# A change to a kernel

A Trainium2 kernel in Tile for eight cores. Each change is traced through the code before it is run; then its result is given, and at the end why.

## The inputs

From the reference program:

~~~python
kernel_name = 'mk_prb_d1_jaxref_r8_962966'
~~~

The reference program's inputs, by name, type and shape, before any split over the cores:

~~~text
L0_attn_h_t: bfloat16 [4, 1024, 128]
L0_attn_W_DQ: bfloat16 [128, 32]
L0_attn_b_DQ: bfloat16 [32]
L0_attn_W_UQ: bfloat16 [32, 1024]
L0_attn_b_UQ: bfloat16 [1024]
L0_attn_W_DKV: bfloat16 [128, 32]
L0_attn_b_DKV: bfloat16 [32]
L0_attn_W_UK: bfloat16 [32, 1024]
L0_attn_b_UK: bfloat16 [1024]
L0_attn_W_UV: bfloat16 [32, 1024]
L0_attn_b_UV: bfloat16 [1024]
L0_attn_W_QR: bfloat16 [32, 256]
L0_attn_b_QR: bfloat16 [256]
L0_attn_W_KR: bfloat16 [128, 32]
L0_attn_b_KR: bfloat16 [32]
L0_attn_W_O: bfloat16 [1024, 128]
L0_attn_b_O: bfloat16 [128]
L0_ffn_gate_w: bfloat16 [128, 8]
L0_ffn_w1: bfloat16 [8, 128, 512]
L0_ffn_b1: bfloat16 [8, 512]
L0_ffn_w2: bfloat16 [8, 512, 128]
L0_ffn_b2: bfloat16 [8, 128]
~~~

## The kernel

This version passes the check below.

~~~python
import concourse.bass as bass
import concourse.tile as tile
from concourse import mybir
from concourse.masks import make_identity
F32 = mybir.dt.float32
BF = mybir.dt.bfloat16
FP16 = mybir.dt.float16
AF = mybir.ActivationFunctionType
ALU = mybir.AluOpType
AX = mybir.AxisListType
EN = mybir.EngineType
NH = 8
MSC = 64.0
DMAX = 3
BIG = 3.0e38
class Task:
    def __init__(self, name, eng, dur, deps, fn, kind, mode, prio, after, release, lag):
        self.name, self.eng, self.dur, self.deps, self.fn = name, eng, dur, deps, fn
        self.kind, self.mode, self.prio, self.after, self.release, self.lag = kind, mode, prio, after, release, lag
        self.end = None
        self.slot = None
class Sched:
    LAT = {"PE": 200.0, "ACT": 190.0, "DVE": 190.0, "POOL": 190.0, "SP": 0.0}
    def __init__(self):
        self.tasks = []
    def add(self, name, eng, dur, deps, fn, kind=None, mode=None, prio=0, after=0.0, release=None, lag=0.0):
        t = Task(name, eng, float(dur), list(deps), fn, kind, mode, prio, after, release, lag)
        self.tasks.append(t)
        return t
    def ready_at(self, t):
        r = t.after
        for d in t.deps:
            if d.end is None:
                return None
            lat = 0.0 if d.eng == t.eng == "PE" else (60.0 if d.eng == t.eng else self.LAT[d.eng])
            r = max(r, d.end + lat + t.lag)
        return r
    def run(self):
        free = {"PE": 0.0, "ACT": 800.0, "DVE": 3000.0, "POOL": 1500.0, "SP": 0.0}
        slots = [100.0, 800.0, 2600.0, 1500.0, 3200.0]
        held = 0
        frees = []
        mode = 128
        todo = list(self.tasks)
        now = 0.0
        while todo:
            best = None
            nxt = [v for v in free.values() if v > now] + [v for v in slots if v is not None and v > now]
            for eng in ("PE", "ACT", "DVE", "POOL", "SP"):
                if free[eng] > now:
                    continue
                c = []
                for t in todo:
                    if t.eng != eng:
                        continue
                    r = self.ready_at(t)
                    if r is None:
                        continue
                    if r > now:
                        nxt.append(r)
                        continue
                    c.append((t, r))
                if eng == "PE":
                    c = self.pick_pe(c, slots, held, now, mode, free)
                else:
                    c.sort(key=lambda x: (x[0].prio, x[1]))
                if c:
                    best = c[0][0]
                    break
            if best is None:
                now = min(v for v in nxt if v > now)
                continue
            t = best
            d = t.dur
            if t.eng == "PE":
                if t.mode is None:
                    t.mode = 128
                if t.mode != mode:
                    d += 109
                    mode = t.mode
                if t.kind != "c":
                    t.slot = t.want
                    for i in t.slot:
                        slots[i] = None
                    t.fn(t.slot[0])
                else:
                    t.fn(None)
            elif t.fn:
                t.fn()
            t.end = now + d
            free[t.eng] = t.end
            if t.release:
                for i in t.release.slot:
                    slots[i] = t.end + 190
            todo.remove(t)
    def pick_pe(self, c, slots, held, now, mode, free):
        ok = [v is not None and v <= now for v in slots]
        nd = sum(1 for t, r in c if t.kind == "d")
        nm = sum(1 for t, r in c if t.kind == "m")
        out = []
        for t, r in c:
            if t.kind == "c":
                out.append(((0.7, t.prio, r), t, r))
                continue
            if t.kind == "a":
                w = [i for i in (0, 1) if ok[i]][:1]
                cls = 0
            elif t.kind == "s":
                w = [2] if ok[2] else ([3, 4] if ok[3] and ok[4] and nd < DMAX and nm == 0 else [])
                cls = 1
            else:
                w = [i for i in (3, 4) if ok[i]][:1]
                cls = 2 if t.kind == "d" else (0.5 if now - r > 1000 else 1.5)
            if w:
                t.want = w
                out.append(((cls, t.prio, r), t, r))
        out.sort(key=lambda x: x[0])
        return [(x[1], x[2]) for x in out]
def input_shard_spec():
    return {"L0_attn_h_t": (("core_a", "core_b"), None, None)}
def kernel(tc, ins, outs):
    nc = tc.nc
    with (
        tc.sbuf_pool(name="cst", bufs=1) as cst,
        tc.sbuf_pool(name="wrk", bufs=1) as wrk,
        tc.psum_pool(name="ps", bufs=1) as ps,
        tc.manual_schedule(engines={EN.PE, EN.Activation, EN.DVE, EN.Pool, EN.SP}),
    ):
        body(tc, nc, ins, outs[0], cst, wrk, ps)
def body(tc, nc, ins, out, cst, wrk, ps):
    x = ins["L0_attn_h_t"]
    W = {k[8:]: v for k, v in ins.items() if k.startswith("L0_attn_") and k != "L0_attn_h_t"}
    G = {k[7:]: v for k, v in ins.items() if k.startswith("L0_ffn_")}
    def row(v):
        return v[:].rearrange("(o n) -> o n", o=1)
    def slot(i, dt=F32):
        return ps.tile([128, 2, 512 if dt == F32 else 1024], dt, name=f"slot{i}", tag=f"slot{i}", bufs=1)
    def one(i, dt=F32):
        return ps.tile([128, 512 if dt == F32 else 1024], dt, name=f"one{i}", tag=f"one{i}", bufs=1)
    nc.scalar.preload_act_table(AF.Sqrt)
    xa = cst.tile([128, 8, 128], BF, name="xa")
    uqk = cst.tile([65, 1024], BF, name="uqk")
    wk = cst.tile([128, 64], BF, name="wk")
    wqr = cst.tile([33, 256], BF, name="wqr")
    wdq = cst.tile([128, 128], BF, name="wdq")
    cqbb = cst.tile([128, 1], BF, name="cqbb")
    gw = cst.tile([128, 8], BF, name="gw")
    w1 = cst.tile([128, 8, 512], BF, name="w1")
    w2 = cst.tile([128, 8, 4, 128], BF, name="w2")
    b1r = cst.tile([8, 512], BF, name="b1r")
    b2c = cst.tile([33, 128], FP16, name="b2c")
    b2r = cst.tile([8, 128], BF, name="b2r")
    uv = cst.tile([32, 1024], BF, name="uv")
    wo = cst.tile([128, 8, 128], BF, name="wo")
    buvr = cst.tile([8, 128], BF, name="buvr")
    bdkv = cst.tile([128, 1], BF, name="bdkv")
    bo = cst.tile([1, 128], BF, name="bo")
    idb = cst.tile([128, 128], BF, name="idb")
    idh = cst.tile([128, 128], FP16, name="idh")
    idm = cst.tile([128, 128], BF, name="idm")
    nc.gpsimd.dma_start(out=uqk[32:33, :], in_=row(W["b_UQ"]))
    make_identity(nc, idb[:])
    nc.gpsimd.memset(cqbb[:], 0.0)
    nc.scalar.dma_start(out=uqk[0:32, :], in_=W["W_UQ"][:, :])
    nc.scalar.dma_start(out=uqk[33:65, :], in_=W["W_UK"][:, :])
    nc.scalar.dma_start(out=wqr[0:32, :], in_=W["W_QR"][:, :])
    nc.scalar.dma_start(out=wdq[:, 0:32], in_=W["W_DQ"][:, :])
    pid = nc.sync.partition_id()
    half = pid % 2
    xf = x[0]
    nc.sync.dma_start(out=xa[:, 0:4, :], in_=xf[bass.ds(half * 512, 512), :].rearrange("(p t) d -> p t d", p=128))
    nc.sync.dma_start(out=wk[:, 0:32], in_=W["W_DKV"][:, :])
    nc.sync.dma_start(out=wk[:, 32:64], in_=W["W_KR"][:, :])
    nc.sync.dma_start(out=xa[:, 4:8, :], in_=xf[bass.ds((1 - half) * 512, 512), :].rearrange("(p t) d -> p t d", p=128))
    nc.gpsimd.dma_start(out=wqr[32:33, :], in_=row(W["b_QR"]))
    nc.gpsimd.dma_start(out=b1r[:], in_=G["b1"][:, :])
    for r in (0, 64):
        nc.gpsimd.dma_start(out=cqbb[r : r + 32, :], in_=W["b_DQ"][:].rearrange("(n o) -> n o", o=1))
    nc.gpsimd.dma_start(out=gw[:], in_=G["gate_w"][:, :])
    for e in (slice(0, 2), slice(2, 5), slice(5, 8)):
        nc.sync.dma_start(out=w1[:, e, :], in_=G["w1"][e].rearrange("e d f -> d e f"))
        nc.sync.dma_start(out=w2[:, e, :, :], in_=G["w2"][e].rearrange("e (p c) d -> p e c d", p=128))
    nc.sync.dma_start(out=uv[:], in_=W["W_UV"][:, :])
    nc.sync.dma_start(out=wo[:], in_=W["W_O"][:, :].rearrange("(h p) d -> p h d", p=128))
    nc.sync.dma_start(out=buvr[:], in_=W["b_UV"][:].rearrange("(h p) -> h p", p=128))
    nc.sync.dma_start(out=b2r[:], in_=G["b2"][:, :])
    nc.sync.dma_start(out=bo[:], in_=row(W["b_O"]))
    for r in range(4):
        nc.sync.dma_start(out=bdkv[32 * r : 32 * r + 32, :], in_=W["b_DKV"][:].rearrange("(n o) -> n o", o=1))
    nc.vector.memset(wdq[:, 32:128], 0.0)
    gts = cst.tile([64, 8, 64], FP16, name="gts")
    nc.vector.memset(gts[:], 0.0)
    combh = cst.tile([128, 4, 33], FP16, name="combh")
    nc.vector.memset(combh[:], 0.0)
    nc.vector.memset(combh[:, :, 32:33], 1.0)
    nc.vector.memset(b2c[:], 0.0)
    nc.vector.tensor_copy(idh[:], idb[:])
    nc.vector.tensor_scalar(idm[:], idb[:], -1.0 / MSC, None, op0=ALU.mult)
    kb = cst.tile([128, 1], F32, name="kb")
    nc.vector.tensor_tensor(kb[:], idb[:, 33:34], idb[:, 97:98], op=ALU.add)
    nc.vector.tensor_scalar(kb[:], kb[:], MSC, None, op0=ALU.mult)
    cqb = cst.tile([128, 1], F32, name="cqb")
    nc.vector.tensor_tensor(cqb[:], idb[:, 32:33], idb[:, 96:97], op=ALU.add)
    mt = cst.tile([128, 16, 128], BF, name="mt")
    nc.vector.memset(mt[:, 0:4, :].rearrange("p a b -> p (a b)"), 0.0)
    cv = cst.tile([128, 8, 33], BF, name="cv")
    eps = cst.tile([128, 1], F32, name="eps")
    nc.vector.memset(eps[:], 1e-5)
    def warm(dst, n):
        for _ in range(n):
            nc.tensor.matmul(dst, lhsT=idb[:], rhs=idb[:], start=True, stop=True, skip_group_check=True)
    xn = cst.tile([128, 8, 128], FP16, name="xn")
    xnT = cst.tile([128, 1024], FP16, name="xnT")
    uqkT = cst.tile([128, 8, 66], BF, name="uqkT")
    wkT = cst.tile([64, 128], BF, name="wkT")
    hk = cst.tile([128, 512], FP16, name="hk")
    b1T = cst.tile([128, 4, 8], F32, name="b1T")
    st6 = cst.tile([128, 8, 6], F32, name="st6")
    mv = cst.tile([128, 8, 2], F32, name="mv")
    rs = cst.tile([128, 8], F32, name="rs")
    nb = cst.tile([128, 8], F32, name="nb")
    def stats(t):
        nc.vector.bn_stats(out=st6[:, t, :], in_=xa[:, t, :])
    def aggr(t):
        nc.vector.bn_aggr(out=mv[:, t, :], in_=st6[:, t, :])
    def std(g):
        q = slice(4 * g, 4 * g + 4)
        nc.scalar.activation(rs[:, q], mv[:, q, 1], AF.Sqrt, bias=eps[:, 0:1])
    def rstd(g):
        q = slice(4 * g, 4 * g + 4)
        nc.vector.reciprocal(rs[:, q], rs[:, q])
    def norm(t):
        nc.vector.tensor_scalar(xn[:, t, :], xa[:, t, :], mv[:, t, 0:1], rs[:, t : t + 1], op0=ALU.subtract, op1=ALU.mult)
    nh = cst.tile([128, 4], F32, name="nh")
    nc.vector.memset(nh[:], -0.5)
    nh = cst.tile([128, 4], F32, name="nh")
    nc.vector.memset(nh[:], -0.5)
    wm = slot(0)
    warm(wm[:, 0, 0:128], 20)
    pt = slot(1, BF)
    for h in range(NH):
        nc.tensor.transpose(pt[:, 0, 66 * h : 66 * h + 65], uqk[0:65, h * 128 : (h + 1) * 128], idb[0:65, 0:65])
    nc.tensor.transpose(pt[0:64, 1, 0:128], wk[:], idb[:])
    warm(wm[:, 0, 0:128], 7)
    ptv = pt[:, 0, 0:528].rearrange("p (h c) -> p h c", h=8)
    nc.scalar.copy(uqkT[:, :, 0:65], ptv[:, :, 0:65])
    nc.scalar.copy(wkT[:], pt[0:64, 1, 0:128])
    nc.gpsimd.tensor_copy(wdq[:, 64:96], wdq[:, 0:32])
    nc.gpsimd.tensor_tensor(cqb[:], cqb[:], cqbb[:], op=ALU.add)
    for t in range(4):
        stats(t)
    for t in range(4):
        aggr(t)
    std(0)
    nc.scalar.preload_act_table(AF.Gelu)
    stats(4)
    stats(5)
    rstd(0)
    gt = slot(2)
    gtv = gt[0:64, 0, 0:272].rearrange("p (h c) -> p h c", h=8)
    for h in range(NH):
        nc.tensor.matmul(gtv[0:32, h, 0:33], lhsT=uqkT[:, h, 33:65], rhs=uqkT[:, h, 0:33], start=True, stop=True, skip_group_check=True)
    for h in range(NH):
        nc.tensor.matmul(gtv[32:64, h, 0:33], lhsT=wqr[0:33, 32 * h : 32 * h + 32], rhs=idb[0:33, 0:33], start=True, stop=True, skip_group_check=True)
    nc.scalar.copy(gts[:, :, 0:33], gtv[:, :, 0:33])
    px = one(0, FP16)
    for t in range(4):
        norm(t)
        nc.tensor.transpose(px[:, t * 128 : (t + 1) * 128], xn[:, t, :], idh[:])
        warm(wm[:, 1, 0:128], 1)
    stats(6)
    nc.vector.tensor_copy(xnT[:, 0:512], px[:, 0:512])
    stats(7)
    pb = slot(1, BF)
    for c in range(4):
        nc.tensor.transpose(pb[:, 1, 256 + 8 * c : 264 + 8 * c], b1r[:, c:512:4], idb[0:8, 0:8])
    nc.scalar.copy(b1T[:].rearrange("p c e -> p (c e)"), pb[:, 1, 256:288])
    hp = slot(2)
    nc.tensor.matmul(hp[:, 1, :], lhsT=wkT[:], rhs=gts[:].rearrange("p h c -> p (h c)"), start=True, stop=True)
    nc.scalar.mul(hk[:], hp[:, 1, :], 1.0 / float(160.0) ** 0.5)
    for t in range(4, 8):
        aggr(t)
    nc.vector.tensor_scalar(rs[:, 4:8], mv[:, 4:8, 1], 1e-5, None, op0=ALU.add)
    nc.gpsimd.tensor_tensor(rs[:, 4:8], rs[:, 4:8], nh[:], op=ALU.pow)
    cq = cst.tile([128, 512], FP16, name="cq")
    kp = cst.tile([128, 4, 1024], FP16, name="kp")
    units = [(st, p) for st in range(4) for p in range(4)]
    pms, qms, pts, ss, us, fin, hts = {}, {}, {}, {}, {}, {}, {}
    def keys_mm(p, i):
        pk = slot(i)
        for g in range(2):
            nc.tensor.matmul(pk[:, g, :], lhsT=hk[:, p * 128 : (p + 1) * 128], rhs=xnT[:, g * 512 : (g + 1) * 512], start=True, stop=True)
        return pk
    def keys_ev(p, pk):
        nc.scalar.activation(kp[:, p, :].rearrange("p (g t) -> p g t", g=2), pk[:], AF.Identity, bias=kb[:, 0:1])
    def s1_mm(k, i):
        st, p = units[k // 2]
        g = k % 2
        if i == 2:
            s = slot(2)
            sv = [s[:, 0, :], s[:, 1, :]]
        else:
            s = [one(0), one(1)]
            sv = [s[0][:], s[1][:]]
        for a in range(2):
            r = slice(64 * a, 64 * a + 64)
            nc.tensor.matmul(sv[a], lhsT=cq[r, st * 128 : (st + 1) * 128], rhs=kp[r, p, g * 512 : (g + 1) * 512], start=True, stop=True)
        return s
    def s1_red(k, s):
        u, g = k // 2, k % 2
        q = u // 2
        if q not in pms:
            pms[q] = (wrk.tile([128, 2, 2, 2], F32, name="pm", tag="pm", bufs=8), [])
        pm, seen = pms[q]
        if isinstance(s, list):
            for a in range(2):
                nc.vector.tensor_reduce(out=pm[:, u % 2, g, a : a + 1], in_=s[a][:], axis=AX.X, op=ALU.max)
        else:
            nc.vector.tensor_reduce(out=pm[:, u % 2, g, :], in_=s[:], axis=AX.X, op=ALU.max)
        seen.append(k)
        if len(seen) == 4:
            nc.vector.tensor_tensor(mt[:, 2 * q : 2 * q + 2, 33:128:64], pm[:, :, 0, :], pm[:, :, 1, :], op=ALU.max)
    def caq_mm(i, m):
        pq = m[:, 0:256].rearrange("p (b s) -> p b s", b=2)
        for b in range(2):
            nc.tensor.matmul(pq[:, b, :], lhsT=mt[:, 2 * i + b, :], rhs=idm[:], start=True, stop=True, skip_group_check=True)
    def caq_ev(i, m):
        pq = m[:, 0:256].rearrange("p (b s) -> p b s", b=2)
        st = i // 2
        qm = wrk.tile([128, 2, 128], FP16, name="qm", tag="qm", bufs=8)
        nc.vector.tensor_tensor(qm[:], pq, cq[:, st * 128 : (st + 1) * 128].unsqueeze(1).to_broadcast([128, 2, 128]), op=ALU.add)
        qms[2 * i], qms[2 * i + 1] = qm[:, 0, :], qm[:, 1, :]
    def up_mm(h, i):
        e = h // 2
        ph = slot(i)
        for b in range(2):
            c = 2 * (h % 2) + b
            nc.tensor.matmul(ph[:, b, :], lhsT=w1[:, e, c:512:4], rhs=xnT[:, 0:512], start=True, stop=True)
        return ph
    def gelu(ph, b, h):
        e, c = h // 2, 2 * (h % 2) + b
        ht = wrk.tile([128, 512], BF, name="ht", tag="ht", bufs=32)
        nc.scalar.activation(ht[:], ph[:, b, :], AF.Gelu, bias=b1T[:, c, e : e + 1])
        hts[e, c] = ht
    lg = cst.tile([128, 4, 8], F32, name="lg")
    top = cst.tile([128, 4, 8], F32, name="top")
    sel = cst.tile([128, 4, 8], F32, name="sel")
    mid = cst.tile([128, 4], F32, name="mid")
    comb = cst.tile([128, 4, 8], F32, name="comb")
    combT = cst.tile([33, 512], FP16, name="combT")
    acc = cst.tile([128, 4, 128], F32, name="acc")
    def down(e, m, ts):
        for t in ts:
            for c in range(4):
                nc.tensor.matmul(m[:, 128 * t : 128 * t + 128], lhsT=hts[e, c][:, t * 128 : (t + 1) * 128], rhs=w2[:, e, c, :], start=(c == 0), stop=(c == 3), skip_group_check=True)
    def down_comb(e, m):
        yw = wrk.tile([128, 4, 128], F32, name="yw", tag="yw", bufs=3)
        nc.vector.tensor_tensor(yw[:], m[:].rearrange("p (t d) -> p t d", t=4), comb[:, :, e].unsqueeze(2).to_broadcast([128, 4, 128]), op=ALU.mult)
        nc.gpsimd.tensor_tensor(acc[:], acc[:], yw[:], op=ALU.add)
    def gate_mm(m):
        pg = m[:, 0:32].rearrange("p (t e) -> p t e", t=4)
        for t in range(4):
            nc.tensor.matmul(pg[:, t, :], lhsT=xnT[:, t * 128 : (t + 1) * 128], rhs=gw[:], start=True, stop=True, skip_group_check=True)
        return lambda: nc.vector.tensor_copy(lg[:], pg)
    def router_a():
        for t in range(4):
            nc.vector.max(out=top[:, t, :], in_=lg[:, t, :])
        nc.vector.tensor_tensor(mid[:], top[:, :, 0], top[:, :, 1], op=ALU.add)
        nc.vector.memset(top[:, :, 2:8], BIG)
        nc.vector.tensor_scalar(mid[:], mid[:], 0.5, None, op0=ALU.mult)
        for t in range(4):
            nc.vector.match_replace(out=sel[:, t, :], in_to_replace=top[:, t, :], in_values=lg[:, t, :], imm_value=-BIG)
        nc.vector.tensor_tensor(comb[:], lg[:], mid[:].unsqueeze(2).to_broadcast([128, 4, 8]), op=ALU.subtract)
    def router_b():
        nc.scalar.activation(comb[:], comb[:], AF.Tanh)
        nc.gpsimd.tensor_scalar(sel[:], sel[:], -BIG, None, op0=ALU.is_equal)
        nc.gpsimd.tensor_scalar(comb[:], comb[:], 0.5, 0.5, op0=ALU.mult, op1=ALU.add)
        nc.gpsimd.tensor_tensor(comb[:], comb[:], sel[:], op=ALU.mult)
        nc.gpsimd.tensor_copy(combh[:, :, 0:8], comb[:])
    def router_T(m):
        pcT = m[0:33, :].bitcast(FP16)[:, 0:512]
        for t in range(4):
            nc.tensor.transpose(pcT[:, t * 128 : (t + 1) * 128], combh[:, t, :], idh[:])
        return lambda: nc.vector.tensor_copy(combT[:], pcT)
    def values(m):
        pv = m[:, 0:256].rearrange("p (t c) -> p t c", t=8)
        for t in range(8):
            nc.tensor.matmul(pv[:, t, :], lhsT=xnT[:, t * 128 : (t + 1) * 128], rhs=wk[:, 0:32], start=True, stop=True, skip_group_check=True)
        return lambda: nc.vector.tensor_copy(cv[:, :, 0:32], pv)
    u0 = slot(0)
    qc = one(1)
    qk = one(0)
    nc.tensor.matmul(u0[:, 0, :], lhsT=w1[:, 0, 0:512:4], rhs=xnT[:, 0:512], start=True, stop=True)
    gelu(u0, 0, 0)
    nc.tensor.matmul(qc[:], lhsT=wdq[:], rhs=xnT[:, 0:512], start=True, stop=True)
    nc.tensor.matmul(qk[:], lhsT=hk[:, 0:128], rhs=xnT[:, 0:512], start=True, stop=True)
    nc.vector.tensor_scalar(cq[:, 0:128], qc[:, 0:128], cqb[:, 0:1], None, op0=ALU.add)
    nc.vector.tensor_scalar(kp[:, 0, 0:512], qk[:], kb[:, 0:1], None, op0=ALU.add)
    u1 = slot(1)
    nc.tensor.matmul(u1[:, 1, :], lhsT=w1[:, 0, 1:512:4], rhs=xnT[:, 0:512], start=True, stop=True)
    gelu(u1, 1, 0)
    px = slot(2, FP16)
    warm(px[:, 1, :].bitcast(F32)[:, 0:128], 10)
    for t in range(4, 8):
        norm(t)
        nc.tensor.transpose(px[:, 0, (t - 4) * 128 : (t - 3) * 128], xn[:, t, :], idh[:])
    nc.vector.tensor_copy(xnT[:, 512:1024], px[:, 0, 0:512])
    nc.vector.tensor_scalar(cq[:, 128:512], qc[:, 128:512], cqb[:, 0:1], None, op0=ALU.add)
    nc.gpsimd.memset(cv[:], 1.0)
    nc.gpsimd.memset(mt[:, 4:16, :].rearrange("p a b -> p (a b)"), 0.0)
    nc.gpsimd.tensor_copy(acc[:], xa[:, 0:4, :])
    uvT = cst.tile([128, 8, 32], BF, name="uvT")
    buvT = cst.tile([128, 8], BF, name="buvT")
    wvo = cst.tile([128, 2, 128], FP16, name="wvo")
    def outw1(m):
        pu = m[:].bitcast(BF)[:, 0:288].rearrange("p (h c) -> p h c", h=9)
        for h in range(NH):
            nc.tensor.transpose(pu[:, h, :], uv[:, h * 128 : (h + 1) * 128], idb[0:32, 0:32])
        nc.tensor.transpose(pu[:, 8, 0:8], buvr[:], idb[0:8, 0:8])
        def ev():
            nc.vector.tensor_copy(uvT[:], pu[:, 0:8, :])
            nc.vector.tensor_copy(buvT[:], pu[:, 8, 0:8])
        return ev
    def outw2(m):
        pvo = m[:, 0:256].rearrange("p (j d) -> p j d", j=2)
        for h in range(NH):
            q = 32 * (h % 4)
            nc.tensor.matmul(pvo[q : q + 32, h // 4, :], lhsT=uvT[:, h, :], rhs=wo[:, h, :], start=True, stop=True, tile_position=(0, q), skip_group_check=True)
        return lambda: nc.vector.tensor_copy(wvo[:], pvo)
    def outw3(m):
        pc = m[0:1, 0:128]
        for h in range(NH):
            nc.tensor.matmul(pc, lhsT=buvT[:, h : h + 1], rhs=wo[:, h, :], start=(h == 0), stop=False)
        for j in range(2):
            nc.tensor.matmul(pc, lhsT=bdkv[:], rhs=wvo[:, j, :], start=False, stop=False)
        nc.tensor.matmul(pc, lhsT=idb[0:1, 0:1], rhs=bo[:], start=False, stop=True)
        nc.gpsimd.tensor_copy(b2c[0:8, :], b2r[:])
        return lambda: nc.vector.tensor_copy(b2c[32:33, :], pc)
    def s2_fill(j, i):
        u, g = j // 2, j % 2
        p = units[u][1]
        s = slot(i)
        for t in range(4):
            for a in range(2):
                r = slice(64 * a, 64 * a + 64)
                k0 = (4 * g + t) * 128
                nc.tensor.matmul(s[:, a, t * 128 : (t + 1) * 128], lhsT=kp[r, p, k0 : k0 + 128], rhs=qms[u][r, :], start=True, stop=True, skip_group_check=True)
        ss[j] = s
    def expo(j):
        u, g = j // 2, j % 2
        if g == 0:
            pts[u] = wrk.tile([128, 2, 1024], BF, name="pT", tag="pT", bufs=5)
        nc.scalar.activation(pts[u][:, :, 512 * g : 512 * g + 512], ss[j][:], AF.Exp)
    def keep_warm(m):
        nc.tensor.matmul(m[:, 128:512], lhsT=idh[:], rhs=xnT[:, 0:384], start=True, stop=True, skip_group_check=True)
    un = {st: cst.tile([128, 8, 32], FP16, name=f"un{st}") for st in range(4)}
    def pv_mm(u, m):
        st, p = units[u]
        po = m[:, 0:66].rearrange("p (a c) -> p a c", a=2)
        for a in range(2):
            for t in range(8):
                nc.tensor.matmul(po[:, a, :], lhsT=pts[u][:, a, t * 128 : (t + 1) * 128], rhs=cv[:, t, :], start=(t == 0), stop=(t == 7), skip_group_check=True)
    def pv_ev(u, m):
        st, p = units[u]
        po = m[:, 0:66].rearrange("p (a c) -> p a c", a=2)
        ri = wrk.tile([128, 2], F32, name="ri", tag="ri", bufs=4)
        nc.vector.reciprocal(ri[:], po[:, :, 32])
        nc.vector.tensor_tensor(un[st][:, 2 * p : 2 * p + 2, :], po[:, :, 0:32], ri[:].unsqueeze(2).to_broadcast([128, 2, 32]), op=ALU.mult)
    ob = [cst.tile([128, 128], BF, name=f"ob{st}") for st in range(4)]
    every = [cst.tile([128, 8, 128], BF, name=f"ev{st}") for st in range(4)]
    of = out[:, :, :].rearrange("b s d -> (b s) d").rearrange("(r p t) d -> p r t d", r=8, p=128)
    def fin2_mm(st, i):
        pT = one(i - 3, FP16)
        for j in range(2):
            nc.tensor.transpose(pT[:, 128 * j : 128 * j + 128], un[st][:, 4 * j : 4 * j + 4, :].rearrange("p h c -> p (h c)"), idh[:])
        return pT
    def fin2_ev(st, pT):
        uT = wrk.tile([128, 2, 128], FP16, name="uT", tag="uT", bufs=2)
        nc.vector.tensor_copy(uT[:].rearrange("p j s -> p (j s)"), pT[:, 0:256])
        fin[st] = uT
    def fin3_mm(st, i):
        pf = one(i - 3)
        for j in range(2):
            nc.tensor.matmul(pf[:, 0:128], lhsT=fin[st][:, j, :], rhs=wvo[:, j, :], start=(j == 0), stop=False)
        nc.tensor.matmul(pf[:, 0:128], lhsT=combT[:, st * 128 : (st + 1) * 128], rhs=b2c[:], start=False, stop=True)
        return pf
    def fin3_ev(st, pf, cc):
        nc.vector.tensor_tensor(ob[st][:], pf[:, 0:128], acc[:, st, :], op=ALU.add)
        cc.remote_dma_broadcast_einops(every[st][:], ob[st][:], remote_sem=cc.sems[st], repeat="R p d -> S p R d")
    def store(st, cc):
        cc.wait_inc(cc.sems[st], 16, acquire=[every[st][:]])
        nc.sync.dma_start(out=of[:, :, st, :], in_=every[st][:])
    sch = Sched()
    add = sch.add
    def misc(name, dur, mm, evdur, deps, after=0.0, prio=5):
        box = {}
        def run(i):
            box["ev"] = mm(one(i - 3))
        a = add(name, "PE", dur, deps, run, kind="m" if prio < 30 else "d", prio=prio, after=after)
        return add(name + "e", "DVE", evdur, [a], lambda: box["ev"](), release=a, prio=0)
    KE, G, R, MT, QE, E2, PVE, C, ACC, F3, PVT = {}, {}, {}, {}, {}, {}, {}, {}, {}, {}, {}
    def chain(name, kind, mode, dur, mm, eng, evdur, ev, deps, evdeps=(), prio=0, evprio=1, after=0.0):
        box = {}
        def run(i):
            box["t"] = mm(i)
        a = add(name, "PE", dur, deps, run, kind=kind, mode=mode, prio=prio, after=after)
        b = add(name + "e", eng, evdur, [a] + list(evdeps), lambda: ev(box["t"]), release=a, prio=evprio)
        return a, b
    def k0_mm(i):
        pk = slot(i)
        nc.tensor.matmul(pk[:, 0, :], lhsT=hk[:, 0:128], rhs=xnT[:, 512:1024], start=True, stop=True)
        return pk
    def k0_ev(pk):
        nc.scalar.activation(kp[:, 0, 512:1024], pk[:, 0, :], AF.Identity, bias=kb[:, 0:1])
    LATE = 2500.0
    KE[0] = chain("k0", "a", 128, 263, k0_mm, "ACT", 571, k0_ev, [], after=LATE, prio=0, evprio=0)[1]
    for p in range(1, 4):
        KE[p] = chain(f"k{p}", "a", 128, 526, lambda i, p=p: keys_mm(p, i), "ACT", 998, lambda t, p=p: keys_ev(p, t), [], after=LATE, prio=2.4 * p - 0.5, evprio=0)[1]
    for h in range(1, 16):
        def ev(t, h=h):
            gelu(t, 0, h)
            gelu(t, 1, h)
        G[h] = chain(f"u{h}", "a", 128, 526, lambda i, h=h: up_mm(h, i), "ACT", 1142, ev, [], prio=h, evprio=h)[1]
    g1 = misc("gate", 80, gate_mm, 98, [], prio=0)
    ra = add("ra", "DVE", 1000, [g1], router_a, prio=0)
    rbt = add("rbt", "ACT", 120, [ra], router_b, prio=0)
    cm = add("cm", "POOL", 1000, [rbt], None)
    for k in range(32):
        u = k // 2
        dep = [KE[units[u][1]]] if (units[u][1] or k % 2) else []
        R[k] = chain(f"s{k}", "s", 64, 263, lambda i, k=k: s1_mm(k, i), "DVE", 1131, lambda t, k=k: s1_red(k, t), dep, prio=k, evprio=2)[1]
    for i in range(8):
        def qmm(q, i=i):
            m = one(q - 3)
            caq_mm(i, m)
            return m
        QE[i] = chain(f"q{i}", "m", 128, 132, qmm, "DVE", 335, lambda m, i=i: caq_ev(i, m), [R[4 * i + b] for b in range(4)], prio=0, evprio=0, after=0.0)[1]
    tbl = add("tbl", "ACT", 1283, list(G.values()) + list(KE.values()) + [rbt], lambda: nc.scalar.preload_act_table(AF.Exp))
    rT = misc("rT", 264, router_T, 331, [cm], after=9000.0, prio=30)
    val = misc("val", 200, values, 250, [], after=14000.0, prio=30)
    w_1 = misc("ow1", 500, outw1, 350, [], after=11000.0, prio=31)
    w_2 = misc("ow2", 540, outw2, 331, [w_1], after=12000.0, prio=31)
    w_3 = misc("ow3", 900, outw3, 200, [w_2], after=12000.0, prio=31)
    for e in range(8):
        box = {}
        def d1(i, e=e, box=box):
            box["m"] = one(i - 3)
            down(e, box["m"], (0, 1))
        def d2(i, e=e, box=box):
            down(e, box["m"], (2, 3))
        def c1(e=e, box=box):
            down_comb(e, box["m"])
        a = add(f"da{e}", "PE", 530, [G[2 * e], G[2 * e + 1]] if e else [G[1]], d1, kind="d", prio=20 + e)
        last = add(f"db{e}", "PE", 530, [a], d2, kind="c", prio=e)
        C[e] = add(f"dc{e}", "DVE", 602, [last, cm], c1, release=a, prio=2)
        ACC[e] = add(f"acc{e}", "POOL", 1217, [C[e]], None)
    with tc.collective(replica_groups=[list(range(8))], shared_outs=[e[:] for e in every], sems=4) as cc:
        for j in range(32):
            u = j // 2
            def smm(i, j=j):
                s2_fill(j, i)
            E2[j] = chain(f"f{j}", "a", 64, 264, smm, "ACT", 904, lambda t, j=j: expo(j), [QE[u // 2]], [tbl] + ([PVT[u - 5]] if u >= 5 else []), prio=100 + j, evprio=100 + j)[1]
            if j % 2 == 1:
                def pmm(i, u=u):
                    m = one(i - 3)
                    keep_warm(m)
                    pv_mm(u, m)
                    return m
                PVT[u], PVE[u] = chain(f"p{u}", "m", 128, 700, pmm, "DVE", 420, lambda m, u=u: pv_ev(u, m), [E2[j - 1], E2[j], val], prio=3, evprio=0)
        for st in range(4):
            f2 = chain(f"x{st}", "m", 128, 132, lambda i, st=st: fin2_mm(st, i), "DVE", 198, lambda t, st=st: fin2_ev(st, t), [PVE[4 * st + p] for p in range(4)], prio=0, evprio=0)[1]
            F3[st] = chain(f"y{st}", "m", 128, 250, lambda i, st=st: fin3_mm(st, i), "DVE", 202, lambda t, st=st: fin3_ev(st, t, cc), [f2, w_3, rT, ACC[7]], [], prio=0, evprio=0)[1]
            add(f"st{st}", "SP", 100, [F3[st]], lambda st=st: store(st, cc), lag=4000.0)
        sch.run()
~~~

## The check

Each version is built for the chip and then run in the instruction-level simulator with its race detector on. The run must end, and the outputs must be finite and agree with the reference within bounds. A version can fail by a data race, a semaphore race, a deadlock, NaN or inf, wrong values, a read of memory that it has not written, or a refusal by the build. The simulator fills memory that was never written with NaN and refuses most reads of bytes that still belong to an earlier tile. Tile gives a tile its slot at its first write; tiles of one tag take their slots in the order in which the code first writes them, while other ready work may be reordered; a deadlock over slots is found when the kernel is built.

## Change 1, to the kernel above

~~~diff
--- before.py
+++ after.py
@@ -12,6 +12,10 @@
 NH = 8
 MSC = 64.0
 DMAX = 3
+FLEAD = 9
+FOLD = (5, 7, 9, 11, 13, 15)
+ABUF = 700.0
+DSTART, DSTEP, RSTART = 9000.0, 2600.0, 5500.0
 BIG = 3.0e38
 class Task:
     def __init__(self, name, eng, dur, deps, fn, kind, mode, prio, after, release, lag):
@@ -32,7 +36,7 @@
         for d in t.deps:
             if d.end is None:
                 return None
-            lat = 0.0 if d.eng == t.eng == "PE" else (60.0 if d.eng == t.eng else self.LAT[d.eng])
+            lat = 0.0 if d.eng == t.eng == "PE" else (190.0 if d.eng == t.eng else self.LAT[d.eng])
             r = max(r, d.end + lat + t.lag)
         return r
     def run(self):
@@ -41,7 +45,7 @@
         held = 0
         frees = []
         mode = 128
-        todo = list(self.tasks)
+        todo = self.todo = list(self.tasks)
         now = 0.0
         while todo:
             best = None
@@ -95,6 +99,7 @@
             todo.remove(t)
     def pick_pe(self, c, slots, held, now, mode, free):
         ok = [v is not None and v <= now for v in slots]
+        act = max(0.0, free["ACT"] - now) + sum(x.dur for x in self.todo if x.eng == "ACT" and x.release is not None and x.release.end is not None)
         nd = sum(1 for t, r in c if t.kind == "d")
         nm = sum(1 for t, r in c if t.kind == "m")
         out = []
@@ -107,13 +112,13 @@
                 cls = 0
             elif t.kind == "s":
                 w = [2] if ok[2] else ([3, 4] if ok[3] and ok[4] and nd < DMAX and nm == 0 else [])
-                cls = 1
+                cls = 1 if act < ABUF else -1
             else:
                 w = [i for i in (3, 4) if ok[i]][:1]
                 cls = 2 if t.kind == "d" else (0.5 if now - r > 1000 else 1.5)
             if w:
                 t.want = w
-                out.append(((cls, t.prio, r), t, r))
+                out.append(((cls, t.mode != mode and cls < 1, t.prio, r), t, r))
         out.sort(key=lambda x: x[0])
         return [(x[1], x[2]) for x in out]
 def input_shard_spec():
@@ -306,20 +311,50 @@
             r = slice(64 * a, 64 * a + 64)
             nc.tensor.matmul(sv[a], lhsT=cq[r, st * 128 : (st + 1) * 128], rhs=kp[r, p, g * 512 : (g + 1) * 512], start=True, stop=True)
         return s
+    def new_pm(q):
+        pms[q] = wrk.tile([128, 2, 2, 2], F32, name="pm", tag="pm", bufs=8)
+        nc.gpsimd.memset(pms[q][:], -BIG)
+    kx = {p: cst.tile([128, 2, 512], FP16, name=f"kx{p}") for p in sorted({u % 4 for u in FOLD})}
+    junk = cst.tile([128, 512], BF, name="junk")
+    def fold_keys(p):
+        nc.gpsimd.tensor_tensor(kx[p][:, 1, :], kp[:, p, 0:512], kp[:, p, 512:1024], op=ALU.subtract)
+        nc.gpsimd.tensor_tensor(kx[p][:, 0, :], kp[:, p, 0:512], kp[:, p, 512:1024], op=ALU.add)
+    def fold_mm(u, i, j):
+        st, p = units[u]
+        if i <= 2:
+            s = slot(i)
+            sv = [s[:, 0, :], s[:, 1, :]]
+        else:
+            s = [one(0), one(1)]
+            sv = [s[0][:], s[1][:]]
+        for a in range(2):
+            r = slice(64 * a, 64 * a + 64)
+            nc.tensor.matmul(sv[a], lhsT=cq[r, st * 128 : (st + 1) * 128], rhs=kx[p][r, j, :], start=True, stop=True)
+        return s, sv
+    def fold_abs(u, t):
+        ab = wrk.tile([128, 2, 512], F32, name="ab", tag="ab", bufs=2)
+        nc.scalar.activation(ab[:], t[0][:], AF.Abs)
+        return ab
+    def fold_max(u, t, ab):
+        q = u // 2
+        if q not in pms:
+            new_pm(q)
+        for a in range(2):
+            nc.vector.tensor_tensor_reduce(out=junk[:], in0=t[1][a], in1=ab[:, a, :], scale=0.5, scalar=-BIG, op0=ALU.add, op1=ALU.max, accum_out=pms[q][:, u % 2, 0, a : a + 1])
     def s1_red(k, s):
         u, g = k // 2, k % 2
         q = u // 2
         if q not in pms:
-            pms[q] = (wrk.tile([128, 2, 2, 2], F32, name="pm", tag="pm", bufs=8), [])
-        pm, seen = pms[q]
+            new_pm(q)
+        pm = pms[q]
         if isinstance(s, list):
             for a in range(2):
                 nc.vector.tensor_reduce(out=pm[:, u % 2, g, a : a + 1], in_=s[a][:], axis=AX.X, op=ALU.max)
         else:
             nc.vector.tensor_reduce(out=pm[:, u % 2, g, :], in_=s[:], axis=AX.X, op=ALU.max)
-        seen.append(k)
-        if len(seen) == 4:
-            nc.vector.tensor_tensor(mt[:, 2 * q : 2 * q + 2, 33:128:64], pm[:, :, 0, :], pm[:, :, 1, :], op=ALU.max)
+    def s1_max(q):
+        pm = pms[q]
+        nc.vector.tensor_tensor(mt[:, 2 * q : 2 * q + 2, 33:128:64], pm[:, :, 0, :], pm[:, :, 1, :], op=ALU.max)
     def caq_mm(i, m):
         pq = m[:, 0:256].rearrange("p (b s) -> p b s", b=2)
         for b in range(2):
@@ -449,10 +484,11 @@
     def expo(j):
         u, g = j // 2, j % 2
         if g == 0:
-            pts[u] = wrk.tile([128, 2, 1024], BF, name="pT", tag="pT", bufs=5)
+            pts[u] = wrk.tile([128, 2, 1024], BF, name="pT", tag="pT", bufs=8)
         nc.scalar.activation(pts[u][:, :, 512 * g : 512 * g + 512], ss[j][:], AF.Exp)
-    def keep_warm(m):
-        nc.tensor.matmul(m[:, 128:512], lhsT=idh[:], rhs=xnT[:, 0:384], start=True, stop=True, skip_group_check=True)
+    def keep_warm(m, n=1):
+        for _ in range(n):
+            nc.tensor.matmul(m[:, 128:512], lhsT=idh[:], rhs=xnT[:, 0:384], start=True, stop=True, skip_group_check=True)
     un = {st: cst.tile([128, 8, 32], FP16, name=f"un{st}") for st in range(4)}
     def pv_mm(u, m):
         st, p = units[u]
@@ -460,12 +496,14 @@
         for a in range(2):
             for t in range(8):
                 nc.tensor.matmul(po[:, a, :], lhsT=pts[u][:, a, t * 128 : (t + 1) * 128], rhs=cv[:, t, :], start=(t == 0), stop=(t == 7), skip_group_check=True)
+    ris = {}
+    def pv_rc(u, m):
+        ris[u] = wrk.tile([128, 2], F32, name="ri", tag="ri", bufs=8)
+        nc.vector.reciprocal(ris[u][:], m[:, 0:66].rearrange("p (a c) -> p a c", a=2)[:, :, 32])
     def pv_ev(u, m):
         st, p = units[u]
         po = m[:, 0:66].rearrange("p (a c) -> p a c", a=2)
-        ri = wrk.tile([128, 2], F32, name="ri", tag="ri", bufs=4)
-        nc.vector.reciprocal(ri[:], po[:, :, 32])
-        nc.vector.tensor_tensor(un[st][:, 2 * p : 2 * p + 2, :], po[:, :, 0:32], ri[:].unsqueeze(2).to_broadcast([128, 2, 32]), op=ALU.mult)
+        nc.vector.tensor_tensor(un[st][:, 2 * p : 2 * p + 2, :], po[:, :, 0:32], ris[u][:].unsqueeze(2).to_broadcast([128, 2, 32]), op=ALU.mult)
     ob = [cst.tile([128, 128], BF, name=f"ob{st}") for st in range(4)]
     every = [cst.tile([128, 8, 128], BF, name=f"ev{st}") for st in range(4)]
     of = out[:, :, :].rearrange("b s d -> (b s) d").rearrange("(r p t) d -> p r t d", r=8, p=128)
@@ -475,14 +513,14 @@
             nc.tensor.transpose(pT[:, 128 * j : 128 * j + 128], un[st][:, 4 * j : 4 * j + 4, :].rearrange("p h c -> p (h c)"), idh[:])
         return pT
     def fin2_ev(st, pT):
-        uT = wrk.tile([128, 2, 128], FP16, name="uT", tag="uT", bufs=2)
+        uT = wrk.tile([128, 2, 128], FP16, name="uT", tag="uT", bufs=4)
         nc.vector.tensor_copy(uT[:].rearrange("p j s -> p (j s)"), pT[:, 0:256])
         fin[st] = uT
     def fin3_mm(st, i):
         pf = one(i - 3)
+        nc.tensor.matmul(pf[:, 0:128], lhsT=combT[:, st * 128 : (st + 1) * 128], rhs=b2c[:], start=True, stop=False)
         for j in range(2):
-            nc.tensor.matmul(pf[:, 0:128], lhsT=fin[st][:, j, :], rhs=wvo[:, j, :], start=(j == 0), stop=False)
-        nc.tensor.matmul(pf[:, 0:128], lhsT=combT[:, st * 128 : (st + 1) * 128], rhs=b2c[:], start=False, stop=True)
+            nc.tensor.matmul(pf[:, 0:128], lhsT=fin[st][:, j, :], rhs=wvo[:, j, :], start=False, stop=(j == 1))
         return pf
     def fin3_ev(st, pf, cc):
         nc.vector.tensor_tensor(ob[st][:], pf[:, 0:128], acc[:, st, :], op=ALU.add)
@@ -498,7 +536,7 @@
             box["ev"] = mm(one(i - 3))
         a = add(name, "PE", dur, deps, run, kind="m" if prio < 30 else "d", prio=prio, after=after)
         return add(name + "e", "DVE", evdur, [a], lambda: box["ev"](), release=a, prio=0)
-    KE, G, R, MT, QE, E2, PVE, C, ACC, F3, PVT = {}, {}, {}, {}, {}, {}, {}, {}, {}, {}, {}
+    UP, KE, G, R, MT, QE, E2, PVE, C, ACC, F3, PVT = {}, {}, {}, {}, {}, {}, {}, {}, {}, {}, {}, {}
     def chain(name, kind, mode, dur, mm, eng, evdur, ev, deps, evdeps=(), prio=0, evprio=1, after=0.0):
         box = {}
         def run(i):
@@ -520,21 +558,39 @@
         def ev(t, h=h):
             gelu(t, 0, h)
             gelu(t, 1, h)
-        G[h] = chain(f"u{h}", "a", 128, 526, lambda i, h=h: up_mm(h, i), "ACT", 1142, ev, [], prio=h, evprio=h)[1]
+        UP[h], G[h] = chain(f"u{h}", "a", 128, 526, lambda i, h=h: up_mm(h, i), "ACT", 1142, ev, [], prio=h, evprio=h)
     g1 = misc("gate", 80, gate_mm, 98, [], prio=0)
-    ra = add("ra", "DVE", 1000, [g1], router_a, prio=0)
+    ra = add("ra", "DVE", 1000, [g1], router_a, prio=1, after=RSTART)
     rbt = add("rbt", "ACT", 120, [ra], router_b, prio=0)
     cm = add("cm", "POOL", 1000, [rbt], None)
     for k in range(32):
         u = k // 2
+        if u in FOLD:
+            continue
         dep = [KE[units[u][1]]] if (units[u][1] or k % 2) else []
-        R[k] = chain(f"s{k}", "s", 64, 263, lambda i, k=k: s1_mm(k, i), "DVE", 1131, lambda t, k=k: s1_red(k, t), dep, prio=k, evprio=2)[1]
+        R[k] = chain(f"s{k}", "s", 64, 263, lambda i, k=k: s1_mm(k, i), "DVE", 1131, lambda t, k=k: s1_red(k, t), dep, prio=k, evprio=1)[1]
+    KX = {p: add(f"kx{p}", "POOL", 2300, [KE[p]], lambda p=p: fold_keys(p), prio=-1) for p in kx}
+    for u in FOLD:
+        box = {}
+        def fb(i, u=u, box=box):
+            box["b"] = fold_mm(u, i, 1)
+        def fabs(u=u, box=box):
+            box["abs"] = fold_abs(u, box["b"])
+        def fa(i, u=u, box=box):
+            box["a"] = fold_mm(u, i, 0)
+        def fm(u=u, box=box):
+            fold_max(u, box["a"], box["abs"])
+        b = add(f"b{u}", "PE", 263, [KX[units[u][1]], UP[15]], fb, kind="a", mode=64, prio=100 + 2 * u - FLEAD)
+        ba = add(f"ab{u}", "ACT", 904, [b], fabs, release=b, prio=100 + 2 * u - FLEAD)
+        a = add(f"a{u}", "PE", 263, [ba], fa, kind="s", mode=64, prio=2 * u, lag=-600.0)
+        R[2 * u] = R[2 * u + 1] = add(f"fm{u}", "DVE", 1220, [a, ba], fm, release=a, prio=1)
     for i in range(8):
         def qmm(q, i=i):
             m = one(q - 3)
             caq_mm(i, m)
             return m
-        QE[i] = chain(f"q{i}", "m", 128, 132, qmm, "DVE", 335, lambda m, i=i: caq_ev(i, m), [R[4 * i + b] for b in range(4)], prio=0, evprio=0, after=0.0)[1]
+        MT[i] = add(f"mt{i}", "DVE", 73, [R[4 * i + b] for b in range(4)], lambda i=i: s1_max(i), prio=0)
+        QE[i] = chain(f"q{i}", "m", 128, 132, qmm, "DVE", 335, lambda m, i=i: caq_ev(i, m), [MT[i]], prio=0, evprio=0)[1]
     tbl = add("tbl", "ACT", 1283, list(G.values()) + list(KE.values()) + [rbt], lambda: nc.scalar.preload_act_table(AF.Exp))
     rT = misc("rT", 264, router_T, 331, [cm], after=9000.0, prio=30)
     val = misc("val", 200, values, 250, [], after=14000.0, prio=30)
@@ -550,7 +606,7 @@
             down(e, box["m"], (2, 3))
         def c1(e=e, box=box):
             down_comb(e, box["m"])
-        a = add(f"da{e}", "PE", 530, [G[2 * e], G[2 * e + 1]] if e else [G[1]], d1, kind="d", prio=20 + e)
+        a = add(f"da{e}", "PE", 530, [G[2 * e], G[2 * e + 1]] if e else [G[1]], d1, kind="d", prio=20 + e, after=DSTART + DSTEP * e)
         last = add(f"db{e}", "PE", 530, [a], d2, kind="c", prio=e)
         C[e] = add(f"dc{e}", "DVE", 602, [last, cm], c1, release=a, prio=2)
         ACC[e] = add(f"acc{e}", "POOL", 1217, [C[e]], None)
@@ -559,14 +615,17 @@
             u = j // 2
             def smm(i, j=j):
                 s2_fill(j, i)
-            E2[j] = chain(f"f{j}", "a", 64, 264, smm, "ACT", 904, lambda t, j=j: expo(j), [QE[u // 2]], [tbl] + ([PVT[u - 5]] if u >= 5 else []), prio=100 + j, evprio=100 + j)[1]
+            E2[j] = chain(f"f{j}", "a", 64, 264, smm, "ACT", 904, lambda t, j=j: expo(j), [QE[u // 2], UP[15]], [tbl] + ([PVT[u - 8]] if u >= 8 else []), prio=100 + j, evprio=100 + j)[1]
             if j % 2 == 1:
-                def pmm(i, u=u):
-                    m = one(i - 3)
-                    keep_warm(m)
+                box = {}
+                def pmm(i, u=u, box=box):
+                    box["m"] = m = one(i - 3)
+                    if u >= 9:
+                        keep_warm(m, 4 if u == 14 else 1)
                     pv_mm(u, m)
-                    return m
-                PVT[u], PVE[u] = chain(f"p{u}", "m", 128, 700, pmm, "DVE", 420, lambda m, u=u: pv_ev(u, m), [E2[j - 1], E2[j], val], prio=3, evprio=0)
+                PVT[u] = add(f"p{u}", "PE", 450 if u < 9 else 700 if u != 14 else 1300, [E2[j - 1], E2[j], val], pmm, kind="m", prio=3)
+                rc = add(f"r{u}", "DVE", 77, [PVT[u]], lambda u=u, box=box: pv_rc(u, box["m"]), prio=0.5)
+                PVE[u] = add(f"p{u}e", "DVE", 135, [rc], lambda u=u, box=box: pv_ev(u, box["m"]), release=PVT[u], prio=0.5)
         for st in range(4):
             f2 = chain(f"x{st}", "m", 128, 132, lambda i, st=st: fin2_mm(st, i), "DVE", 198, lambda t, st=st: fin2_ev(st, t), [PVE[4 * st + p] for p in range(4)], prio=0, evprio=0)[1]
             F3[st] = chain(f"y{st}", "m", 128, 250, lambda i, st=st: fin3_mm(st, i), "DVE", 202, lambda t, st=st: fin3_ev(st, t, cc), [f2, w_3, rT, ACC[7]], [], prio=0, evprio=0)[1]
~~~

### Trace

1. Diff hunk by hunk.
 - Constants: `FLEAD`, `FOLD`, `ABUF`, `DSTART`, `DSTEP`, `RSTART`.
 - `Sched`: same-engine latency 190, `self.todo`, the `act` backlog, class -1 for kind "s", and a mode term in the sort key.
 - New `new_pm`, `kx`, `junk`, `fold_keys`, `fold_mm`, `fold_abs` (tag `ab`, bufs=2) and `fold_max`.
 - `s1_red` loses `seen`; `s1_max` becomes its own task.
 - `pT` 5 to 8, `uT` 2 to 4, `ri` 4 to 8; `keep_warm` gains a count; `pv_ev` is split by `pv_rc`.
 - `fin3_mm` puts the combT matmul first.
 - The task graph gains `kx`, `b`, `ab`, `a`, `fm` and `mt`, plus later starts for `ra` and `da`.

2. Does the host scheduler still run? `c` entries have key `(0.7, prio, r)` and the others four fields beginning with cls in {-1, 0, 0.5, 1, 1.5, 2}. 0.7 never ties with another kind, so a bool is never weighed against the wrong field, and mixed lengths do no harm. `self.todo` is the same list object that `todo.remove(t)` shortens. `x.release.end` exists on every Task. `t.mode` of a misc task is None, which only makes the bool true. Closed.

3. Arithmetic of the fold. `kx[p][:,1]` = k1-k2 and `[:,0]` = k1+k2. The score is linear in the keys: row 32 has cq = 1, and row 33 has cq = 0 because `wdq[:, 32:64]` is zero and `cqb` is nonzero there only through `idb[:,32:33]`, `idb[:,96:97]`. So the two matmuls give A+B and A-B, and 0.5*((A+B)+|A-B|) = max(A,B). `fold_max` reduces it by max from -BIG into `pm[:, u%2, 0, a]`. The g=1 half is -3e38 from the memset, finite in fp32, so `s1_max` takes the g=0 value. This maximum only shifts the exponent, through `idm` and `kb`, and divides out in `pv_ev`; FP16 rounding of kx therefore cannot bend the result much.

4. Who writes pm before it is read? `new_pm` runs at the first reduction of each q: u=0 for q=0, and whichever of 4 or 5 comes first for q=2. Its Pool memset precedes the DVE write in program order, and Tile orders the overlap. `MT[i]` depends on `R[4i..4i+3]`; for u=5, R[10]=R[11]=fm5. Units 2i and 2i+1 are both covered before `s1_max(i)`, and `caq_mm` depends on MT. q runs 0..7 with bufs=8, so no reuse. Closed by the dependency list and the tile tracking.

5. Operands of `fold_max`: in0 is PSUM, in1 is `ab` in SBUF, so there is only one tensor from PSUM, as the Trainium skill's PSUM page asks. `accum_out` is F32 in SBUF and `junk` is BF16 in SBUF. `fold_keys` touches only SBUF on Pool. `AF.Abs` reads two banks of one slot as [128, 2, 512]; the skill's ScalarE page places abs in every table set, so its place before or after the Exp load is immaterial. Is the builder strict about the bf16 `junk` output? The accumulation itself is fp32; nothing printed refuses it.

6. PSUM slots. `b{u}` is kind "a", i in {0,1}, so `slot(i)`; release follows `ab{u}`. `a{u}` is kind "s", i=2 or the pair [3,4], matching `if i <= 2`. `release=a` frees every index in `t.slot`. The two K=64 matmuls at rows 0 and 64 go to different banks: `s[:,0]` and `s[:,1]`, or `one(0)` and `one(1)`. The row-tile collision does not arise.

7. The `a{u}` lag of -600: ready is ab.end+190-600, before Abs ends in host time. But `ba.end` is set only after `fabs` has been traced, so `fold_max` always finds `box["abs"]`, and the true wait is on the tile. Only order on the queue changes.

8. Slot reuse of `ab`: six tiles, two slots. ab9 needs fm5 done, ab11 needs fm7, ab13 fm9, ab15 fm11. No task edge says so. Can a cycle form? It would need ab9 traced before fm5.
 - First trip: b5 needs UP[15], about 20 us after fifteen gelu pairs. Its prio 101 stands with f0 100, f1 101; b7 is 105 and b9 109. f0..f7 and b5, b7 come before b9, about 9 us of ACT.
 - a5 has prio 10 against the s tasks left (k from 12), so it takes slot 2 next; fm5 ends a few us after ab5, well ahead of ab9.
 - Middle: ab13 (117) against fm9. f8..f15 stand between; a9 has prio 18, ahead of s20.
 - Last: ab15 (121) against fm11. a11 (22) follows s20 and s21. If f tasks starved, b15 could be pulled forward. After 20 us ACT has about 32+6 operations of 904, 34 us, while DVE has about ten reductions, six folds, some downs and the PV evacuations, under 30 us. ACT is the busier, so the b tasks keep their spacing.
 The margin is a timing margin on the host clock, not an edge; estimated, not simulated exactly. It stays the weakest place.

9. `pT` with bufs=8: expo for u>=8 carries `PVT[u-8]`, so slot u-8 has its readers traced first. The even half allocates before the odd, having the lower prio and the earlier PE task. `ri` with 8 slots: `p{u}e` frees the one-bank that later p tasks need, and only two such banks exist, so `ri[u-8]` has been read before `ri[u]`. Closed.

10. `fin3_mm`: combT matmul start=True, K=33, writes all 128 output partitions and columns 0:128; the two wvo matmuls accumulate, stop at j=1. Deps `[f2, w_3, rT, ACC[7]]` cover combT, b2c, wvo. For u<9 without `keep_warm`, the PV groups start themselves; the second group's `start` clears bits only after the first has ended. Columns 128:512 are never read.

11. Space: two kx 4 KiB, junk 1 KiB, ab 8 KiB, pT +12 KiB, uT +1 KiB, about 26 KiB over a total near 125 KiB, below 208 KiB.

12. Weighing: no wrong arithmetic and no unwritten read was found. The riskiest new access is the two-slot `ab` reuse; `prio=100 + 2 * u - FLEAD` against a's prio `2 * u` keeps fm two folds ahead. A build-time slot deadlock remains the second possibility, with a builder complaint about the new reduce after that. The forecast is a pass.

Verdict before the run: it passes the check (chance of passing: 81 in 100).

### Result

The version passed the check.

## Why change 1 passed

A near version deadlocked:

~~~text
concourse.bass_interp.DeadlockException: Deadlock detected!
Tile uT_1428 (needed by I-1429, InstTensorCopy from kernel.py::482) is waiting for a slot of tag 'uT' (without tag= or offset=, a tile's tag is its name) of pool 'wrk' (bufs=2); all of that tag's slots are held by uT_1163, uT_1272.
Tile one0_1446 (needed by I-1447, InstMatmult from kernel.py::487) is waiting for a slot of tag 'one0' (without tag= or offset=, a tile's tag is its name) of pool 'ps' (bufs=1); all of that tag's slots are held by one0_1412.
If the tiles on a line above must be live at the same time, raise bufs= for their tag or give some of them another tag.
[cut]
~~~

From that version to this one (the hunks that bear on the fault; 8 others are left out):

~~~diff
--- before.py
+++ after.py
@@ -479,12 +514,12 @@
         return pT
     def fin2_ev(st, pT):
-        uT = wrk.tile([128, 2, 128], FP16, name="uT", tag="uT", bufs=2)
+        uT = wrk.tile([128, 2, 128], FP16, name="uT", tag="uT", bufs=4)
         nc.vector.tensor_copy(uT[:].rearrange("p j s -> p (j s)"), pT[:, 0:256])
         fin[st] = uT
     def fin3_mm(st, i):
         pf = one(i - 3)
+        nc.tensor.matmul(pf[:, 0:128], lhsT=combT[:, st * 128 : (st + 1) * 128], rhs=b2c[:], start=True, stop=False)
         for j in range(2):
-            nc.tensor.matmul(pf[:, 0:128], lhsT=fin[st][:, j, :], rhs=wvo[:, j, :], start=(j == 0), stop=False)
-        nc.tensor.matmul(pf[:, 0:128], lhsT=combT[:, st * 128 : (st + 1) * 128], rhs=b2c[:], start=False, stop=True)
+            nc.tensor.matmul(pf[:, 0:128], lhsT=fin[st][:, j, :], rhs=wvo[:, j, :], start=False, stop=(j == 1))
         return pf
     def fin3_ev(st, pf, cc):
~~~

The weakest place is the slot count of `uT`. The near version has `bufs=2`; this one has `bufs=4` in `fin2_ev`. The code's `for st in range(4)` makes four such tiles, so no `uT` slot is ever reused and the copy can never wait for one.

The near run shows the wait. `uT_1428`, needed by the TensorCopy I-1429, waits while `uT_1163` and `uT_1272` hold both slots. The matmul I-1447 waits for `one0`, held by `one0_1412`. By the hunk's line numbers, I-1429 (line 482) is the copy in `fin2_ev`, and I-1447 (line 487) opens a `fin3_mm`, whose reads would free an older `uT`. `one0_1412` is likely the third block's transpose output, which I-1429 must read before the bank is free; then each waits for the other. The rule, a tile waits while its tag's slots are all held, is the message's.

The y tasks need `w_3`, `rT` and `ACC[7]`, and the x tasks do not, so three x evacuations can be traced before any y. The starting kernel also has `bufs=2`; likely only its issue order, with y0 written before the third `uT`, protected it (not run).

Putting the combT matmul first in `fin3_mm` does not break the cycle, since the group still needs its `one` bank. Of the lines shown, only the extra slots do.

On a chip. No chip run of this version is shown, and a pass in the simulator leaves that open.

The trace in hindsight. No step decided it: step 1 listed "`uT` 2 to 4" and step 11 counted its 1 KiB, but none asked what two slots would do. So the pass was forecast without closing the risk that the near run shows.

Step 8 miscounts twice. "f0..f7 and b5, b7 come before b9": b9 has priority 109 and f8 has 108, so f8 precedes it too, eleven operations, about 9.9 us. "f8..f15 stand between": between 109 and 117 stand f10 to f16 and b11, with f9 and f17 tied at the ends. Step 2's remark that a mode of None "only makes the bool true" holds only where `cls < 1`; at class 1.5 or 2 the term is False, which is harmless.

Step 8's DVE load and fold spacing are estimates. The pass settles, for this schedule, the `ab` doubt and step 5's doubt over the bf16 `junk` output.

To carry over. When a hand scheduler lets evacuations run ahead of the tasks that read their tiles, count how many tiles of that tag can be written before the first reader is traced, and check whether that reader needs a PSUM bank held by a waiting evacuation.
